# A change to a kernel

A Trainium2 kernel in Tile for eight cores. Each change is traced through the code before it is run; then its result is given, and at the end why.

## The inputs

From the reference program:

~~~python
kernel_name = 'mk_flamingo_gated_d1_seqx_r4_1fc376'
~~~

The reference program's inputs, by name, type and shape, before any split over the cores:

~~~text
x: bfloat16 [16, 128, 1024]
ctx_4096: bfloat16 [16, 128, 1024]
mask_1x1xSxS2_ff0: bfloat16 [1, 1, 128, 128]
g_xattn: bfloat16 [1]
g_ffn: bfloat16 [1]
L0_xattn_q_proj_w: bfloat16 [4096, 1024]
L0_xattn_k_proj_w: bfloat16 [1024, 1024]
L0_xattn_v_proj_w: bfloat16 [1024, 1024]
L0_xattn_o_proj_w: bfloat16 [1024, 4096]
L0_xattn_q_norm_w: bfloat16 [128]
L0_xattn_k_norm_w: bfloat16 [128]
L0_ffn_A: bfloat16 [64, 16, 1024]
L0_ffn_B: bfloat16 [64, 1024, 16]
L0_ffn_Wr: bfloat16 [64, 1024]
~~~

## The kernel

This version passes the check below.

~~~python
from contextlib import ExitStack
from concourse import mybir
from concourse.masks import make_identity
from concourse.replica_groups import get_cc_xor_peer_info
BF = mybir.dt.bfloat16
F32 = mybir.dt.float32
ACT = mybir.ActivationFunctionType
ALU = mybir.AluOpType
X = mybir.AxisListType.X
P = 128
D = 1024
SLOT = 4104
NB = 2
TOK = 256
KVH = 8
REP = 4
HD = 128
NE = 64
RANK = 16
EPS = 1e-5
def input_shard_spec():
    c = ("core_a", "core_b", "hbm")
    return {"x": (c, None, None), "ctx_4096": (c, None, None)}
def kernel(tc, ins, outs):
    nc = tc.nc
    x = ins["x"]
    ctx = ins["ctx_4096"]
    mask = ins["mask_1x1xSxS2_ff0"]
    wq = ins["L0_xattn_q_proj_w"]
    wk = ins["L0_xattn_k_proj_w"]
    wv = ins["L0_xattn_v_proj_w"]
    wo = ins["L0_xattn_o_proj_w"]
    wa = ins["L0_ffn_A"]
    wb = ins["L0_ffn_B"]
    wr = ins["L0_ffn_Wr"]
    out = outs[0]
    pid = nc.sync.partition_id()
    pid_act = nc.scalar.partition_id()
    with ExitStack() as es:
        const = es.enter_context(tc.sbuf_pool(name="const", bufs=1))
        wk2 = es.enter_context(tc.sbuf_pool(name="wk2", bufs=2))
        ring = es.enter_context(tc.sbuf_pool(name="ring", bufs=13, reuse_waits="tile"))
        ps = es.enter_context(tc.psum_pool(name="ps", bufs=1))
        ident = const.tile([P, P], BF, name="ident")
        make_identity(nc, ident[:])
        ones = const.tile([P, 1], BF, name="ones")
        nc.vector.memset(ones[:], 1.0)
        nc.scalar.preload_act_table_set("natural_log_exp_and_others")
        warm = const.tile([P, 512], BF, name="warm")
        nc.vector.memset(warm[:], 0.0)
        for i in range(9):
            pw = ps.tile([P, 512], F32, name="acc", bufs=2)
            nc.tensor.matmul(pw[:], lhsT=warm[:, 0:P], rhs=warm[:], start=True, stop=True)
        ctxT = wk2.tile([P, 8, TOK], BF, name="ch", bufs=1)
        wkT = []
        def slot():
            return ring.tile([P, SLOT], BF, name="w")
        def wchunk(src, t=None, off=0):
            t = slot() if t is None else t
            rows, cols = src.shape
            v = t[:, off:off + rows * cols // P].rearrange("p (c r) -> p c r", r=rows)
            nc.sync.dma_start_transpose(v, src)
            return v
        KCUT = [(0, 128), (128, 256), (256, 512), (512, 768), (768, 1024)]
        kslots = [slot(), slot()]
        for n, (r0, r1) in enumerate(KCUT):
            if n < 2:
                nc.sync.dma_start_transpose(ctxT[:, :, n * P:(n + 1) * P], ctx[n, :, :])
            wkT.append(wchunk(wk[r0:r1, :], kslots[r0 // 512], r0 % 512 * 8))
        g2 = const.tile([P, 2], BF, name="g2")
        nc.gpsimd.dma_start(g2[:, 0:1], ins["g_xattn"][:].partition_broadcast(P))
        nc.gpsimd.dma_start(g2[:, 1:2], ins["g_ffn"][:].partition_broadcast(P))
        nw = const.tile([P, 2], BF, name="nw")
        nc.gpsimd.dma_start(nw[:, 0:1], ins["L0_xattn_q_norm_w"][:].rearrange("(p o) -> p o", o=1))
        nc.gpsimd.dma_start(nw[:, 1:2], ins["L0_xattn_k_norm_w"][:].rearrange("(p o) -> p o", o=1))
        maskb = const.tile([P, P], BF, name="maskb")
        nc.gpsimd.dma_start(maskb[:], mask[:, :, :, :].rearrange("a b q k -> (a b q) k"))
        wvT = [wchunk(wv[0:512, :])]
        xb = const.tile([P, NB, D], BF, name="xb")
        nc.sync.dma_start(xb[:], x[:, :, :].rearrange("b t d -> t b d"))
        wvT.append(wchunk(wv[512:1024, :]))
        wqT = [wchunk(wq[g * 512:(g + 1) * 512, :]) for g in range(KVH)]
        wrT = const.tile([P, 8, NE], BF, name="wrT")
        th = const.tile([P, 2], F32, name="th")
        nc.vector.tensor_scalar(th[:], g2[:], 20.0, -20.0, ALU.min, ALU.max)
        nc.scalar.activation(th[:], th[:], ACT.Exp, scale=2.0)
        nc.vector.tensor_scalar(th[:], th[:], 1.0, None, ALU.add)
        nc.vector.reciprocal(th[:], th[:])
        nc.vector.tensor_scalar(th[:], th[:], -2.0, 1.0, ALU.mult, ALU.add)
        wqk = const.tile([P, 1], F32, name="wqk")
        nc.vector.tensor_tensor(wqk[:], nw[:, 0:1], nw[:, 1:2], ALU.mult)
        epsb = const.tile([P, 2], F32, name="epsb")
        nc.vector.memset(epsb[:, 0:1], EPS)
        nc.vector.memset(epsb[:, 1:2], EPS * HD)
        def rsqrt_into(dst, src, scale, eps_ap):
            nc.scalar.activation(dst, src, ACT.Ln, scale=scale, bias=eps_ap)
            nc.scalar.activation(dst, dst, ACT.Exp, scale=-0.5)
        es.enter_context(tc.manual_schedule(engines={mybir.EngineType.PE}))
        kT = const.tile([P, NB, KVH, P], BF, name="kT")
        kn = wk2.tile([P, NB, D], BF, name="km", bufs=1)
        v = const.tile([P, NB, D], BF, name="v")
        hT = const.tile([P, 8, TOK], BF, name="hT")
        def k_norm(h, b, pk):
            sq = wk2.tile([P, 4, HD], F32, name="ksq")
            nc.scalar.activation(sq[:], pk[:], ACT.Square)
            ss = wk2.tile([P, 4], F32, name="kss")
            nc.vector.tensor_reduce(ss[:], sq[:], X, ALU.add)
            rk = wk2.tile([P, 4], F32, name="rk")
            rsqrt_into(rk[:], ss[:], 1.0 / HD, epsb[:, 0:1])
            nc.vector.tensor_tensor(
                kn[:, b, h * 512:(h + 1) * 512].rearrange("p (a b) -> p a b", b=HD), pk[:],
                rk[:].unsqueeze(2).to_broadcast([P, 4, HD]), ALU.mult)
        def k_T(b):
            pt = ps.tile([P, D], BF, name="pt", bufs=1)
            for g in range(KVH):
                nc.tensor.transpose(pt[:, g * P:(g + 1) * P], kn[:, b, g * P:(g + 1) * P], ident[:])
            nc.vector.tensor_scalar(kT[:, b, :, :], pt[:].rearrange("p (g t) -> p g t", g=KVH), wqk[:], None, ALU.mult)
        def v_proj(h, b):
            pv = ps.tile([P, 512], F32, name="acc", bufs=2)
            for i in range(8):
                nc.tensor.matmul(pv[:], lhsT=ctxT[:, i, b * P:(b + 1) * P], rhs=wvT[h][:, i, :],
                                 start=(i == 0), stop=(i == 7))
            nc.scalar.copy(v[:, b, h * 512:(h + 1) * 512], pv[:])
        def layernorm(src):
            st = wk2.tile([P, 2, 6], F32, name="st")
            for i in range(2):
                nc.vector.bn_stats(st[:, i, :], src[:, i * 512:(i + 1) * 512])
            mv = wk2.tile([P, 2], F32, name="mv")
            nc.vector.bn_aggr(mv[:], st[:])
            rs = wk2.tile([P, 1], F32, name="rs")
            rsqrt_into(rs[:], mv[:, 1:2], 1.0, epsb[:, 0:1])
            hn = wk2.tile([P, D], BF, name="hn")
            nc.vector.tensor_scalar(hn[:], src, mv[:, 0:1], rs[:], ALU.subtract, ALU.mult)
            return hn
        def hn_T(hn, dstT_b, tag):
            pt = ps.tile([P, D], BF, name=tag, bufs=1 if tag == "pt" else 2)
            for i in range(8):
                nc.tensor.transpose(pt[:, i * P:(i + 1) * P], hn[:, i * P:(i + 1) * P], ident[:])
            pv = pt[:].rearrange("p (i t) -> p i t", i=8)
            nc.scalar.copy(dstT_b[:, 0:4, :], pv[:, 0:4, :])
            nc.vector.tensor_copy(dstT_b[:, 4:8, :], pv[:, 4:8, :])
        for h in range(2):
            pks = [ps.tile([P, 4, HD], F32, name="acc", bufs=2) for _ in range(NB)]
            for (r0, r1), w in zip(KCUT, wkT):
                if r0 // 512 != h:
                    continue
                n0, n1 = r0 - h * 512, r1 - h * 512
                for b in range(NB):
                    for i in range(8):
                        nc.tensor.matmul(pks[b][:].rearrange("p a b -> p (a b)")[:, n0:n1],
                                         lhsT=ctxT[:, i, b * P:(b + 1) * P], rhs=w[:, i, :],
                                         start=(i == 0), stop=(i == 7))
            for b in range(NB):
                k_norm(h, b, pks[b])
        for b in range(NB):
            v_proj(0, b)
            k_T(b)
        hns = [layernorm(xb[:, b, :]) for b in range(NB)]
        v_proj(1, 0)
        for b in range(NB):
            hn_T(hns[b], hT[:, :, b * P:(b + 1) * P], ("pt", "av")[b])
        v_proj(1, 1)
        aT = const.tile([P, KVH * REP, TOK], BF, name="aT")
        qs, rqs, scs, pns, pTs = {}, {}, {}, {}, {}
        def q_head(g, h):
            w = wqT[g]
            if h == 0:
                qs[g] = (wk2.tile([P, REP, TOK], BF, name="qT"), wk2.tile([P, REP, TOK], BF, name="q2"))
            qT, q2 = qs[g]
            if h % 2 == 0:
                qs["p"] = ps.tile([P, 2, TOK], F32, name="acc", bufs=2)
            pq = qs["p"]
            for i in range(8):
                nc.tensor.matmul(pq[:, h % 2, :], lhsT=w[:, i, h * P:(h + 1) * P], rhs=hT[:, i, :],
                                 start=(i == 0), stop=(i == 7))
            if h % 2:
                nc.scalar.copy(qT[:, h - 1:h + 1, :], pq[:])
                for k in (h - 1, h):
                    nc.gpsimd.tensor_tensor(q2[:, k, :], qT[:, k, :], qT[:, k, :], ALU.mult)
        def q_rms(g):
            q2 = qs[g][1]
            pss = ps.tile([P, NB, REP], F32, name="ss", bufs=1)
            for h in range(REP):
                for b in range(NB):
                    nc.tensor.matmul(pss[:, b, h:h + 1], lhsT=q2[:, h, b * P:(b + 1) * P], rhs=ones[:],
                                     start=True, stop=True)
            rq = wk2.tile([P, NB, REP], F32, name="rq")
            rsqrt_into(rq[:], pss[:], 1.0, epsb[:, 1:2])
            rqs[g] = rq
        def scores(g, b):
            sc = ps.tile([P, REP, P], F32, name="sc", bufs=2)
            for h in range(REP):
                nc.tensor.matmul(sc[:, h, :], lhsT=qs[g][0][:, h, b * P:(b + 1) * P], rhs=kT[:, b, g, :],
                                 start=True, stop=True)
            scs[g, b] = sc
        def softmax(g, b):
            sc, rq = scs.pop((g, b)), rqs[g]
            s = wk2.tile([P, REP, P], F32, name="s", bufs=3)
            for h in range(REP):
                nc.vector.scalar_tensor_tensor(s[:, h, :], sc[:, h, :], rq[:, b, h:h + 1], maskb[:],
                                               ALU.mult, ALU.add)
            nm = wk2.tile([P, REP], F32, name="nm")
            nc.vector.tensor_reduce(nm[:], s[:], X, ALU.max, negate=True)
            e = wk2.tile([P, REP, P], BF, name="e", bufs=3)
            sm = wk2.tile([P, REP], F32, name="sm")
            for h in range(REP):
                nc.scalar.activation(e[:, h, :], s[:, h, :], ACT.Exp, bias=nm[:, h:h + 1],
                                     accum_out=sm[:, h:h + 1])
            rc = wk2.tile([P, REP], F32, name="rc")
            nc.vector.reciprocal(rc[:], sm[:])
            pn = wk2.tile([P, REP, P], BF, name="pn", bufs=3)
            for h in range(REP):
                nc.vector.tensor_scalar(pn[:, h, :], e[:, h, :], rc[:, h:h + 1], None, ALU.mult)
            pns[g, b] = pn
        def p_T(g, b):
            pn = pns.pop((g, b))
            pt = ps.tile([P, D], BF, name="pt", bufs=1)
            for h in range(REP):
                nc.tensor.transpose(pt[:, h * P:(h + 1) * P], pn[:, h, :], ident[:])
            pT = wk2.tile([P, REP * P], BF, name="pT")
            nc.vector.tensor_copy(pT[:], pt[:, :REP * P])
            pTs[g, b] = pT
        def p_v(g, b):
            pT = pTs.pop((g, b))
            av = ps.tile([P, REP * P], F32, name="av", bufs=2)
            nc.tensor.matmul(av[:], lhsT=v[:, b, g * P:(g + 1) * P], rhs=pT[:], start=True, stop=True)
            nc.scalar.copy(aT[:, g * REP:(g + 1) * REP, b * P:(b + 1) * P],
                           av[:].rearrange("p (h t) -> p h t", h=REP))
        woT = []
        po = {}
        def o_unit(b, h, w):
            if w == 0:
                po[b, h] = ps.tile([P, 512], F32, name="acc", bufs=2)
            for c in range(4):
                nc.tensor.matmul(po[b, h][:], lhsT=aT[:, w * 4 + c, b * P:(b + 1) * P],
                                 rhs=woT[w][:, c, h * 512:(h + 1) * 512],
                                 start=(w == 0 and c == 0), stop=(w == 7 and c == 3))
        o0 = [(0, h, w) for h, w in [(0, 0), (0, 1), (0, 2), (0, 3), (1, 0), (1, 1), (0, 4), (0, 5), (0, 6), (1, 2),
                                     (0, 7)] + [(1, w) for w in range(3, KVH)]]
        for h in range(REP):
            q_head(0, h)
        for g in range(KVH + 1):
            if g < KVH:
                woT.append(wchunk(wo[:, g * 512:(g + 1) * 512]))
            def fill(n):
                if g + 1 < KVH:
                    q_head(g + 1, n)
                else:
                    o_unit(*o0.pop(0))
            fill(0)
            if g >= 2:
                p_v(g - 2, 1)
            if g < KVH:
                scores(g, 0)
            fill(1)
            if g < KVH:
                q_rms(g)
                scores(g, 1)
                softmax(g, 0)
                softmax(g, 1)
            fill(2)
            if g >= 1:
                p_T(g - 1, 0)
            fill(3)
            if g >= 1:
                p_v(g - 1, 0)
                p_T(g - 1, 1)
        fill(0)
        p_v(KVH - 1, 1)
        while o0:
            fill(0)
        waT = [wchunk(wa[:, :, h * 512:(h + 1) * 512].rearrange("k r d -> (k r) d")) for h in range(2)]
        nc.sync.dma_start_transpose(wrT[:], wr[:, :])
        bt = []
        for q in range(4):
            t = slot()
            src = wb[:, q * 256:(q + 1) * 256, :].rearrange("k d r -> k (d r)")
            nc.sync.dma_start(t[0::2, 8:8 + 4096], src)
            nc.sync.dma_start(t[1::2, 0:4096], src)
            bt.append(t[:, 8:SLOT].rearrange("p (d r) -> p d r", r=RANK))
        x1 = const.tile([P, NB, D], F32, name="x1")
        h2T = wk2.tile([P, 8, TOK], BF, name="ch", bufs=1)
        def x1_ln(b):
            for h in range(2):
                sl = slice(h * 512, (h + 1) * 512)
                nc.vector.scalar_tensor_tensor(x1[:, b, sl], po[b, h][:], th[:, 0:1], xb[:, b, sl], ALU.mult, ALU.add)
            return layernorm(x1[:, b, :])
        mine = wk2.tile([P, NB, D], BF, name="km", bufs=1)
        def router(b):
            pr = ps.tile([P, NE], F32, name="ss", bufs=1)
            for i in range(8):
                nc.tensor.matmul(pr[:], lhsT=h2T[:, i, b * P:(b + 1) * P], rhs=wrT[:, i, :], start=(i == 0), stop=(i == 7))
            s0 = wk2.tile([P, NE], F32, name="s0")
            nc.vector.tensor_copy(s0[:], pr[:])
            m1 = wk2.tile([P, 8], F32, name="m1")
            nc.vector.max(m1[:], s0[:])
            s1 = wk2.tile([P, NE], F32, name="s1")
            nc.vector.match_replace(s1[:], m1[:], s0[:], -3.0e38)
            m2 = wk2.tile([P, 8], F32, name="m2")
            nc.vector.max(m2[:], s1[:])
            s2 = wk2.tile([P, NE], F32, name="s2")
            nc.vector.match_replace(s2[:], m2[:], s1[:], -3.0e38)
            sel = wk2.tile([P, NE], F32, name="sel")
            nc.vector.tensor_tensor(sel[:], s2[:], s0[:], ALU.is_lt)
            nm1 = wk2.tile([P, 1], F32, name="nm1")
            nc.vector.tensor_scalar(nm1[:], m1[:, 0:1], -1.0, None, ALU.mult)
            eg = wk2.tile([P, NE], F32, name="eg")
            nc.scalar.activation(eg[:], s0[:], ACT.Exp, bias=nm1[:])
            gs = wk2.tile([P, NE], F32, name="gs")
            gsum = wk2.tile([P, 1], F32, name="gsum")
            nc.vector.scalar_tensor_tensor(gs[:], eg[:], 1.0, sel[:], ALU.mult, ALU.mult, accum_out=gsum[:])
            gd = wk2.tile([P, NE, 2], BF, name="gd")
            nc.vector.tensor_copy(gd[:], gs[:].unsqueeze(2).to_broadcast([P, NE, 2]))
            fs = wk2.tile([P, 1], F32, name="fs")
            nc.vector.reciprocal(fs[:], gsum[:])
            nc.vector.tensor_scalar(fs[:], fs[:], th[:, 1:2], 2.0, ALU.mult, ALU.mult)
            return gd, fs
        def gate_T(gd):
            pg = ps.tile([P, D], BF, name="av", bufs=2)
            nc.tensor.transpose(pg[:, 0:P], gd[:].rearrange("p k h -> p (k h)"), ident[:])
            gT = wk2.tile([P, P], BF, name="gT")
            nc.scalar.copy(gT[:], pg[:, 0:P])
            return gT
        def ffn_a(b, jp):
            ph = ps.tile([P, 4, P], F32, name="sc", bufs=2)
            for jj in range(4):
                j = jp * 4 + jj
                for i in range(8):
                    nc.tensor.matmul(ph[:, jj, :], lhsT=waT[i // 4][:, i % 4, j::8],
                                     rhs=h2T[:, i, b * P:(b + 1) * P], start=(i == 0), stop=(i == 7))
            return ph
        def gated(hg, ph, gT, jp):
            for q in range(2):
                j = jp * 4 + q * 2
                nc.vector.tensor_tensor(hg[:, j:j + 2, :], ph[:, q * 2:q * 2 + 2, :],
                                        gT[:].unsqueeze(1).to_broadcast([P, 2, P]), ALU.mult)
        PIECES = [(0, 0, 512), (0, 512, 256), (0, 768, 256)] + [(1, d, 256) for d in range(0, D, 256)]
        ebuf = [slot() for _ in range(4)]
        every = [ebuf[b * 2 + d0 // 512][:, d0 % 512 * 8:(d0 % 512 + n) * 8].rearrange("p (r f) -> p r f", r=8)
                 for b, d0, n in PIECES]
        cc = es.enter_context(tc.collective(replica_groups=[list(range(8))], shared_outs=every, sems=len(PIECES)))
        def ffn_b(k, hg, fs):
            b, d0, n = PIECES[k]
            pb = ps.tile([P, 512], F32, name="acc", bufs=2)
            for q in range(n // 256):
                for j in range(8):
                    nc.tensor.matmul(pb[:, q * 256:(q + 1) * 256], lhsT=hg[:, j, :], rhs=bt[d0 // 256 + q][:, :, j],
                                     start=(j == 0), stop=(j == 7))
            sl = slice(d0, d0 + n)
            nc.vector.scalar_tensor_tensor(mine[:, b, sl], pb[:, 0:n], fs[:], x1[:, b, sl], ALU.mult, ALU.add)
            for arm in tc.SwitchCoreId([mybir.EngineType.Pool], n=512):
                base = arm.logical - arm.logical % 8
                peers = [get_cc_xor_peer_info(base + r, r, node_id_4=arm.node_id_4) for r in range(1, 8)]
                r = arm.logical % 8
                if r:
                    to = peers[r - 1]
                    cc.remote_dma(every[k][:, r, :], mine[:, b, sl], remote_sem=cc.sems[k], pid=to.peer_pid,
                                  routing_id=to.peer_routing_id, dma_engine_mask=to.peer_dma_mask)
                else:
                    if k == 0:
                        cc.wait_entry_barrier(synchronizes=every)
                    cc.wait_inc(cc.sems[k], sum(bin(q.peer_dma_mask).count("1") for q in peers), acquire=[every[k]])
            ov = out[:, :, :].rearrange("(r b) p d -> p r b d", b=NB)
            nc.scalar.dma_start(out=ov[:, 0, b, sl], in_=mine[:, b, sl], cond=(pid_act == 0))
            nc.sync.dma_start(out=ov[:, 1:8, b, sl], in_=every[k][:, 1:8, :], cond=(pid == 0))
        hn0 = x1_ln(0)
        for n, (h, w) in enumerate([(0, w) for w in range(4)] + [(1, w) for w in range(4)] +
                                   [(0, w) for w in range(4, 8)] + [(1, w) for w in range(4, 8)]):
            o_unit(1, h, w)
            if n == 7:
                hn_T(hn0, h2T[:, :, 0:P], "pt")
            if n == 9:
                gd, fs0 = router(0)
        hn1 = x1_ln(1)
        gT0 = gate_T(gd)
        hg0 = wk2.tile([P, 8, P], BF, name="hg")
        for jp in range(2):
            gated(hg0, ffn_a(0, jp), gT0, jp)
        ffn_b(0, hg0, fs0)
        hn_T(hn1, h2T[:, :, P:TOK], "pt")
        ffn_b(1, hg0, fs0)
        gd, fs1 = router(1)
        ph0 = ffn_a(1, 0)
        ph1 = ffn_a(1, 1)
        gT1 = gate_T(gd)
        hg1 = wk2.tile([P, 8, P], BF, name="hg")
        gated(hg1, ph0, gT1, 0)
        gated(hg1, ph1, gT1, 1)
        ffn_b(2, hg0, fs0)
        for k in range(3, len(PIECES)):
            ffn_b(k, hg1, fs1)
~~~

## The check

Each version is built for the chip and then run in the instruction-level simulator with its race detector on. The run must end, and the outputs must be finite and agree with the reference within bounds. A version can fail by a data race, a semaphore race, a deadlock, NaN or inf, wrong values, a read of memory that it has not written, or a refusal by the build. The simulator fills memory that was never written with NaN and refuses most reads of bytes that still belong to an earlier tile. Tile gives a tile its slot at its first write; tiles of one tag take their slots in the order in which the code first writes them, while other ready work may be reordered; a deadlock over slots is found when the kernel is built.

## Change 1, to the kernel above

~~~diff
--- before.py
+++ after.py
@@ -140,7 +140,7 @@
             nc.scalar.copy(dstT_b[:, 0:4, :], pv[:, 0:4, :])
             nc.vector.tensor_copy(dstT_b[:, 4:8, :], pv[:, 4:8, :])
         for h in range(2):
-            pks = [ps.tile([P, 4, HD], F32, name="acc", bufs=2) for _ in range(NB)]
+            pks = [ps.tile([P, 4, HD], F32, name=("acc", "sc")[h], bufs=2) for _ in range(NB)]
             for (r0, r1), w in zip(KCUT, wkT):
                 if r0 // 512 != h:
                     continue
@@ -174,7 +174,8 @@
                 nc.tensor.matmul(pq[:, h % 2, :], lhsT=w[:, i, h * P:(h + 1) * P], rhs=hT[:, i, :],
                                  start=(i == 0), stop=(i == 7))
             if h % 2:
-                nc.scalar.copy(qT[:, h - 1:h + 1, :], pq[:])
+                with tc.high_priority():
+                    nc.scalar.copy(qT[:, h - 1:h + 1, :], pq[:])
                 for k in (h - 1, h):
                     nc.gpsimd.tensor_tensor(q2[:, k, :], qT[:, k, :], qT[:, k, :], ALU.mult)
         def q_rms(g):
@@ -185,7 +186,8 @@
                     nc.tensor.matmul(pss[:, b, h:h + 1], lhsT=q2[:, h, b * P:(b + 1) * P], rhs=ones[:],
                                      start=True, stop=True)
             rq = wk2.tile([P, NB, REP], F32, name="rq")
-            rsqrt_into(rq[:], pss[:], 1.0, epsb[:, 1:2])
+            with tc.high_priority():
+                rsqrt_into(rq[:], pss[:], 1.0, epsb[:, 1:2])
             rqs[g] = rq
         def scores(g, b):
             sc = ps.tile([P, REP, P], F32, name="sc", bufs=2)
@@ -208,24 +210,28 @@
                                      accum_out=sm[:, h:h + 1])
             rc = wk2.tile([P, REP], F32, name="rc")
             nc.vector.reciprocal(rc[:], sm[:])
-            pn = wk2.tile([P, REP, P], BF, name="pn", bufs=3)
+            pn = wk2.tile([P, REP, P], BF, name="pn", bufs=5)
             for h in range(REP):
                 nc.vector.tensor_scalar(pn[:, h, :], e[:, h, :], rc[:, h:h + 1], None, ALU.mult)
             pns[g, b] = pn
         def p_T(g, b):
             pn = pns.pop((g, b))
-            pt = ps.tile([P, D], BF, name="pt", bufs=1)
-            for h in range(REP):
-                nc.tensor.transpose(pt[:, h * P:(h + 1) * P], pn[:, h, :], ident[:])
-            pT = wk2.tile([P, REP * P], BF, name="pT")
-            nc.vector.tensor_copy(pT[:], pt[:, :REP * P])
+            if b == 0:
+                pTs["t"] = ps.tile([P, NB, REP * P], BF, name="pt", bufs=1)
+            pt = pTs["t"]
+            for h in range(REP):
+                nc.tensor.transpose(pt[:, b, h * P:(h + 1) * P], pn[:, h, :], ident[:])
+            pT = wk2.tile([P, REP * P], BF, name="pT", bufs=3)
+            with tc.high_priority():
+                nc.vector.tensor_copy(pT[:], pt[:, b, :])
             pTs[g, b] = pT
         def p_v(g, b):
             pT = pTs.pop((g, b))
             av = ps.tile([P, REP * P], F32, name="av", bufs=2)
             nc.tensor.matmul(av[:], lhsT=v[:, b, g * P:(g + 1) * P], rhs=pT[:], start=True, stop=True)
-            nc.scalar.copy(aT[:, g * REP:(g + 1) * REP, b * P:(b + 1) * P],
-                           av[:].rearrange("p (h t) -> p h t", h=REP))
+            with tc.high_priority():
+                nc.scalar.copy(aT[:, g * REP:(g + 1) * REP, b * P:(b + 1) * P],
+                               av[:].rearrange("p (h t) -> p h t", h=REP))
         woT = []
         po = {}
         def o_unit(b, h, w):
@@ -235,11 +241,13 @@
                 nc.tensor.matmul(po[b, h][:], lhsT=aT[:, w * 4 + c, b * P:(b + 1) * P],
                                  rhs=woT[w][:, c, h * 512:(h + 1) * 512],
                                  start=(w == 0 and c == 0), stop=(w == 7 and c == 3))
-        o0 = [(0, h, w) for h, w in [(0, 0), (0, 1), (0, 2), (0, 3), (1, 0), (1, 1), (0, 4), (0, 5), (0, 6), (1, 2),
-                                     (0, 7)] + [(1, w) for w in range(3, KVH)]]
+        o0 = [(0, h, w) for h, w in [(0, 0), (0, 1), (0, 2), (0, 3), (1, 0), (1, 1), (1, 2), (1, 3), (0, 4), (0, 5),
+                                     (1, 4), (0, 6), (0, 7)] + [(1, w) for w in range(5, KVH)]]
         for h in range(REP):
             q_head(0, h)
-        for g in range(KVH + 1):
+        toT, toV = [], []
+        DELAY = 2
+        for g in range(KVH + DELAY):
             if g < KVH:
                 woT.append(wchunk(wo[:, g * 512:(g + 1) * 512]))
             def fill(n):
@@ -248,25 +256,27 @@
                 else:
                     o_unit(*o0.pop(0))
             fill(0)
-            if g >= 2:
-                p_v(g - 2, 1)
+            if toV:
+                p_v(*toV.pop(0))
             if g < KVH:
                 scores(g, 0)
             fill(1)
+            if toV:
+                p_v(*toV.pop(0))
             if g < KVH:
                 q_rms(g)
                 scores(g, 1)
                 softmax(g, 0)
                 softmax(g, 1)
-            fill(2)
-            if g >= 1:
-                p_T(g - 1, 0)
-            fill(3)
-            if g >= 1:
-                p_v(g - 1, 0)
-                p_T(g - 1, 1)
-        fill(0)
-        p_v(KVH - 1, 1)
+                toT += [(g, 0), (g, 1)]
+            for b in range(NB):
+                fill(2 + b)
+                if g >= DELAY:
+                    toV.append(toT.pop(0))
+                    p_T(*toV[-1])
+        for b in range(NB):
+            fill(0)
+            p_v(*toV.pop(0))
         while o0:
             fill(0)
         waT = [wchunk(wa[:, :, h * 512:(h + 1) * 512].rearrange("k r d -> (k r) d")) for h in range(2)]
~~~

### Trace

1. The hunks, in order.
 - K projection: the second half's PSUM pair moves from tag `acc` to tag `sc`, both with `bufs=2`.
 - `q_head`: the PSUM copy into `qT` is wrapped in `tc.high_priority()`.
 - `q_rms`: the Ln/Exp pair writing `rq` is wrapped likewise.
 - `softmax`: `pn` goes from 3 to 5 slots.
 - `p_T`: one `pt` tile `[P, NB, REP * P]` is kept under `pTs["t"]` and shared by b = 0 and 1; `pT` goes from 2 to 3 slots, and its copy is wrapped.
 - `p_v`: the copy into `aT` is wrapped.
 - `o0`: the order of the sixteen output-projection units changes.
 - Main loop: it runs to `KVH + DELAY` = 10 trips, with queues `toT` and `toV`, and gets a new tail.

2. PSUM budget. The tags stay `acc` 2, `pt` 1, `av` 2, `ss` 1 and `sc` 2, eight banks. The `sc` tile of the K phase is `[P, 4, HD]` F32, 4*128*4 = 2048 bytes, one bank, the same as in `scores`. The new `pt` is 2*512*2 = 2048 bytes, also one bank. Could `scores(0, 0)` be starved of `sc`? Its slot is released by `k_norm(1, 0)`, whose readers of `pk` need nothing that PE issues after the K matmuls. The wait is met.

3. Shared `pt`. `p_T(g, 0)` fills `pt[:, 0, :]`, VectorE copies it, and PE fills `pt[:, 1, :]` of the same bank. Can PE write while VectorE reads? The Trainium skill's PSUM page says that two engines on the same bank and quadrant collide even at different addresses. Both accesses go through one tile, and Tile serializes same-bank pairs of two engines within a tensor, so the second set of transposes is ordered behind the copy. Clearing of written bits is harmless here: these transposes overwrite and nothing accumulates in that bank. The key "t" never meets `pTs.pop((g, b))`, whose keys are pairs.

4. Slots of `pn`. At g = 0 and 1 four tiles are made with no `p_T`. At g = 2 `softmax(2, 0)` takes the fifth, and `softmax(2, 1)` needs a sixth while only five exist. Does PE need that sixth tile before it frees one? After `scores(2, 1)`, PE order is `q_head(3, 2)`, then `p_T(0, 0)`, which reads the first `pn` and frees it. `q_head(3, 2)` needs `acc`, freed by a ScalarE copy of an earlier pair, and `p_T(0, 0)` needs `pt`, last used by `hn_T`. Neither depends on `pn` of (2, 1), so a schedule exists and no slot cycle appears.

5. Slots of `pT`. At g = 2 `toV` gets (0, 0) and (0, 1). At g = 3 `p_v(0, 0)` follows `fill(0)` and `p_v(0, 1)` follows `fill(1)`, before two new tiles are made. At most two are outstanding, against three slots.

6. SBUF growth is 2*1024 bytes for `pn` and 1024 for `pT`, 3 KiB. The ring is about 13*8208 = 106,704 bytes; const is about 44 KB and `wk2` about 51 KB, near 202,000 of about 212,800 usable. The margin exceeds 5 KiB.

7. The priority wrappers change no operand, engine or memory. The definition of `tc.high_priority` is not printed; no fault rests on it.

8. Count of fills. For g = 0 to 6 `fill` calls `q_head(g + 1, n)` with n = 0, 1, 2, 3, so all heads to g = 7 are made. From g = 7 it pops `o0`, four times a trip: twelve pops over g = 7, 8, 9. `o0` has 13 + 3 = 16 entries, covering both h and all w once, so the list never runs dry.

9. Does each popped unit find its `aT` written? `o_unit(0, h, w)` reads `aT[:, w * 4 + c, 0:128]`, written by the copy in `p_v(w, 0)`.
 - g = 7: pops (0,0) to (0,3). `p_v(3, 0)` was issued at g = 6, so these are written. `p_v(4, *)` is issued here, then `p_T(5, *)`.
 - g = 8: pops (1,0) to (1,3), all written. `p_v(5, *)` is issued, then `p_T(6, *)`.
 - g = 9: `fill(0)` pops (0,4), then `p_v(6, 0)`; `fill(1)` pops (0,5), then `p_v(6, 1)`; `fill(2)` pops (1,4), then `p_T(7, 0)`; `fill(3)` pops (0,6), then `p_T(7, 1)`. All four are written.
 - Tail, b = 0: `fill(0)` pops the thirteenth entry, (0,7). Only the next line, `p_v(*toV.pop(0))`, issues `p_v(7, 0)`.

10. The thirteenth unit therefore reads `aT[:, 28:32, 0:128]` before any code has written those bytes. Could another line have written them? `aT` has one writer, the copy in `p_v`, and group 7, b = 0 is covered solely by `p_v(7, 0)`. Could Tile put the read after the write? Dependencies follow the order of the code, so the later copy becomes a write after this read, and PE is under `manual_schedule`, so its order stands as written. Before the change, `p_v(7, 0)` was issued in trip g = 8 and (0,7) was popped after the loop, so the fault is new.

11. What do the bytes hold? `aT` is a `const` tile with one slot and its own tag, so no earlier tile left data there; they were never written. They hold the NaN fill, and the matmul reads them as `lhsT`.

12. The remaining places: (1,5) to (1,7) need `p_v(5..7, 0)`; (1,5) is popped at b = 1 and the last two after it, by which time `p_v(7, 0)` is issued. The batch 1 units come after `p_v(7, 1)`. Only (0,7) is early.

13. Ranking. Slots, banks and space hold. The read of unwritten `aT` happens on every schedule. The forecast is a failure by reading never-written memory, with NaN as the second way the same fault could be reported.

Verdict before the run: it reads memory that it has not written, or goes out of bounds (chance of passing: 3 in 100).

### Result

The version read memory that it had not written, or went out of bounds.

~~~text
concourse.bass_interp.WorkerFailure: Worker process crashed during simulation: 1 (exit code 1), 2 (exit code 1), 3 (exit code 1), 4 (exit code 1), 5 (exit code 1), 6 (exit code 1), 7 (exit code 1), 8 (exit code 1)
Worker 1 raised RuntimeError: Attempt to read data for sbuf tensor aT_414 (id: 54) accessed memory that's uninitialized
(The other workers' errors are in this exception's `raised`, and on stderr.)
~~~

## Trying a fix

Steps 9 and 10 found it: the message's uninitialized `aT_414` is tensor `aT`, read by the thirteenth unit (0, 7) before `p_v(7, 0)`. The new `o0` order sets it off. A repair must pop (0, 7) fourteenth or later; (1, 5), already fed by `p_v(5, 0)`, can go thirteenth.

~~~diff
--- before.py
+++ after.py
@@ -243,5 +243,5 @@
                                  start=(w == 0 and c == 0), stop=(w == 7 and c == 3))
         o0 = [(0, h, w) for h, w in [(0, 0), (0, 1), (0, 2), (0, 3), (1, 0), (1, 1), (1, 2), (1, 3), (0, 4), (0, 5),
-                                     (1, 4), (0, 6), (0, 7)] + [(1, w) for w in range(5, KVH)]]
+                                     (1, 4), (0, 6), (1, 5), (0, 7), (1, 6), (1, 7)]]
         for h in range(REP):
             q_head(0, h)
~~~

The first tail fill now reads group 5 of `aT`, written from trip g = 8; (0, 7) follows `p_v(7, 0)`. There are still sixteen units, and each `po` still starts at w = 0 and stops at w = 7, so slots, banks and space do not change. The remaining risk is a race or a collective fault that the early crash hid; the send code is untouched, so a pass is likely. Chance of passing: 93 in 100.

The patched version passed the check.

The run confirms that moving `(0, 7)` behind `p_v(7, 0)` clears the refused read; the patched version was not run on a chip. It cures the fault by order alone and gives up no part of the change. The cause's "A repair must pop (0, 7) fourteenth or later" is too strong: putting `p_v(*toV.pop(0))` before `fill(0)` in the tail should serve too, untested. Its "The new `o0` order sets it off" names the wrong hunk: the new order moves `(0, 7)` from the eleventh pop to the thirteenth, which is later. The `toV` queue together with the added trip of delay moves `p_v(7, 0)` out of the loop into the tail, behind the thirteenth pop, and the new order does not move `(0, 7)` far enough to follow it. The other hunks passed together; none is proven alone.

## Why change 1 failed

The rule is the stated check, a read of memory not written. Conflicting accesses are ordered as the code writes them, and PE is under `manual_schedule`, so no scheduling turns an early read into a late one. Before the change, the old `o0` held `(0, 7)` until its eleventh pop, after the loop's eight, with its producer already issued inside the loop. After it, the loop makes twelve pops and leaves `p_v(7, 0)` to the tail, where it follows the thirteenth. The old order would not have served with the new loop either: its ninth unit, `(0, 6)`, would be popped by `fill(0)` at g = 9, before `p_v(6, 0)`.

A chip would be harmed (not run): group 7's attention arrives after the product was taken, so whatever lay in `aT` enters `po[0, 0]`. The code settles that.

The trace in hindsight. The forecast before the first run was right. Steps 8 to 10 decided it, and they hold. The result settles the choice left in step 13: the read was refused before any NaN was reported. The patched version keeps the shared `pt`, the five `pn` slots and the three `pT` slots, so the doubts closed in steps 2 to 6 stayed closed under the check. Step 7 left open the definition of `tc.high_priority`, which is not printed; the patched version passed with the wrappers in place.

To carry over. When a software pipeline gains a trip of delay or its filler list is reordered, number the pops and check for each filler unit, tail included, that the producer of its slice comes earlier in the order in which the code issues its work.
